# A change to a kernel

A Trainium2 kernel in raw Bass. Each change is traced through the code before it is run; then its result is given, and at the end why.

## The inputs

The reference program's inputs, by name, type and shape:

~~~text
x: float32 [128, 64, 256]
adj: int32 [128, 64, 64]
L0_gnn_W_proj: float32 [256, 256]
L0_gnn_W_att: float32 [8, 64]
L0_gnn_b_att: float32 [8]
L1_gnn_attn_w: float32 [3, 512]
L1_gnn_attn_b: float32 [3]
L1_gnn_W1: float32 [3, 256, 1024]
L1_gnn_b1: float32 [3, 1024]
L1_gnn_W2: float32 [3, 1024, 256]
L1_gnn_b2: float32 [3, 256]
L1_gnn_g1: float32 [3, 256]
L1_gnn_beta1: float32 [3, 256]
L1_gnn_g2: float32 [3, 256]
L1_gnn_beta2: float32 [3, 256]
~~~

## The kernel

This version passes the check below. Parts that the changes do not touch are left out, as marked.

~~~python
from contextlib import ExitStack
import concourse.bass as bass
from concourse import mybir
F32 = mybir.dt.float32
F32R = mybir.dt.float32r
I32 = mybir.dt.int32
ALU = mybir.AluOpType
ACT = mybir.ActivationFunctionType
AX = mybir.AxisListType.X
P = 128
NEG = -1e30
SLOPE = 0.2
EPS = 1e-5
def at_least(eng, sem, value):
    if not isinstance(value, int) or value > 0:
        eng.wait_ge(sem, value)
def pause(eng, sem, value, own):
    if not isinstance(value, int) or value > 0:
        eng.wait_ge(sem, value)
        eng.sem_inc(own, 1)
class Steps:
    def __init__(self, eng, sem, per):
        self.eng, self.sem, self.per, self.base, self.k = eng, sem, per, 0, 0
    def unit(self, n):
        assert self.k in (0, self.per), self.k
        self.base, self.k = n * self.per, 0
    def done(self, instruction):
        self.k += 1
        instruction.then_inc(self.sem, 1)
    def wait(self):
        self.eng.wait_ge(self.sem, self.base + self.k)
def graph_net(nc, x, adj, w_proj, w_att, b_att, attn_w, attn_b, w1, b1, w2, b2, g1, beta1, g2, beta2, out):
    B, N, D = x.shape
    H, K2 = w_att.shape
    HK = K2 // 2
    L, _, F = w1.shape
    NT = B * N // P
    GPT = P // N
    KD = D // P
    CF = F // P
# ... lines 41 to 46 left out
    WC = D + 2 * H
    HC = HK + 1
    RING = 2
# ... lines 50 to 52 left out
    res_d = nc.dram_tensor("first_block_out", (P, NT, D), F32, kind="Internal").ap()
    act_d = nc.dram_tensor("second_block_in", (P, NT, D), F32, kind="Internal").ap()
# ... lines 55 to 57 left out
    with ctx:
        def sb(name, shape, dt=F32, where=None):
            return (where or ctx).enter_context(nc.sbuf_tensor(name, shape, dt))
        def sem(name):
            return ctx.enter_context(nc.semaphore(name))
        bank = [ctx.enter_context(nc.psum_tensor(f"bank{i}", [P, 512], F32)) for i in range(8)]
        ident = sb("ident", [P, P])
        node_of = sb("node_of", [P, N])
        same_graph = sb("same_graph", [P, P])
        minus_half = sb("minus_half", [P, TG])
        w1_hi, w1_lo = (sb(n, [P, L, KD, F], F32R) for n in ("w1_hi", "w1_lo"))
        w2_hi, w2_lo = (sb(n, [P, L, CF, D], F32R) for n in ("w2_hi", "w2_lo"))
        b1_col = sb("b1_col", [P, L, CF])
        g1_row, c1_row, g2_row, beta2_row = (sb(n, [P, L, D]) for n in ("g1_row", "c1_row", "g2_row", "beta2_row"))
        att_row = sb("att_row", [P, L, 2, D])
# ... lines 73 to 75 left out
        wcat_hi, wcat_lo = (sb(n, [P, KD, WC], F32R, where=projection) for n in ("wcat_hi", "wcat_lo"))
        batt_row = sb("batt_row", [P, H], where=projection)
        with setup:
            stage = sb("stage", [P, 2, KD * F], where=setup)
            wcat = sb("wcat", [P, KD, WC], where=setup)
            watt_row = sb("watt_row", [P, 2, H, HK], where=setup)
            prod = sb("prod", [P, H, HK], where=setup)
            b1_raw = sb("b1_raw", [P, L, CF], where=setup)
            g1_col, beta1_col = (sb(n, [P, L, KD], where=setup) for n in ("g1_col", "beta1_col"))
            b2_row = sb("b2_row", [P, L, D], where=setup)
            s_w = [sem(f"stage_loaded{i}") for i in range(2)]
            s_col, s_rows, s_cat = sem("columns_loaded"), sem("rows_loaded"), sem("wcat_loaded")
            s_fill, s_const = sem("consts_filled"), sem("consts_made")
            s_bias, s_scaled = sem("bias_products"), sem("weights_scaled")
            s_hi, s_lo, s_su = sem("weight_hi"), sem("weight_lo"), sem("setup_vector")
            s_b1, s_same = sem("bias_kept"), sem("same_graph_made")
# ... lines 92 to 94 left out
            def _(sp):
                with nc.allow_non_contiguous_dma(reason="small columns"):
                    for k in range(KD):
                        sp.dma_start(wcat[:, k, 0:D], w_proj[k * P:(k + 1) * P, :]).then_inc(s_cat, 16)
                    for i in range(2):
                        sp.dma_start(watt_row[:, i], w_att[:, i * HK:(i + 1) * HK].rearrange("(a h) k -> a h k", a=1)
                                     .broadcast_to([P, H, HK])).then_inc(s_cat, 16)
# ... lines 102 to 104 left out
                    for n, (l, which) in enumerate(JOBS):
                        if n >= 2:
                            sp.wait_ge(s_lo, n - 1 + 1)
                        if which == 1:
                            sp.dma_start(stage[:, n % 2, :].rearrange("p (c f) -> p c f", c=KD),
# ... lines 110 to 114 left out
            def _(pool):
                pool.memset(ident[:], 0.0).then_inc(s_fill, 1)
                pool.memset(node_of[:], 0.0).then_inc(s_fill, 1)
                pool.memset(minus_half[:], -0.5).then_inc(s_const, 1)
                pool.wait_ge(s_fill, 2)
                pool.affine_select(out=ident[:], in_=ident[:], compare_op=ALU.not_equal, fill=1.0, base=0,
# ... lines 121 to 126 left out
                with nc.allow_non_contiguous_dma(reason="broadcast rows"):
                    for l in range(L):
                        for dst, src in ((g1_row, g1), (c1_row, beta1), (g2_row, g2), (beta2_row, beta2), (b2_row, b2)):
                            pool.dma_start(dst[:, l, :], row(src[l], D)).then_inc(s_rows, 16)
                        pool.dma_start(att_row[:, l].rearrange("p a d -> p (a d)"), row(attn_w[l], 2 * D)).then_inc(s_rows, 16)
                    pool.dma_start(attb_row[:], row(attn_b, L)).then_inc(s_rows, 16)
                    pool.dma_start(batt_row[:], row(b_att, H)).then_inc(s_rows, 16)
                pool.wait_ge(s_rows, 16 * (6 * L + 2))
                pool.tensor_tensor(c1_row[:], c1_row[:], b2_row[:], ALU.add).then_inc(s_const, 1)
            @blk.tensor
            def _(pe):
                pe.wait_ge(s_col, 48)
                for l in range(L):
                    n = 2 * l
                    pe.wait_ge(s_w[0], 16 * (l + 1))
                    for c in range(CF):
                        for k in range(KD):
                            mm = pe.matmul(bank[0][:, l * CF + c:l * CF + c + 1],
                                           stage[:, n % 2, k * F + c * P:k * F + (c + 1) * P], beta1_col[:, l, k:k + 1],
                                           start=(k == 0), stop=(k == KD - 1))
                    mm.then_inc(s_bias, 1)
            @blk.scalar
            def _(act):
                act.wait_ge(s_su, 2 * KD * 2)
                act.copy(wcat_hi[:], wcat[:]).then_inc(s_hi, 1)
                for n, (l, which) in enumerate(JOBS):
                    if which == 1:
                        act.wait_ge(s_scaled, (l + 1) * KD)
                        act.copy(w1_hi[:, l].rearrange("p c f -> p (c f)"), stage[:, n % 2, :]).then_inc(s_hi, 1)
                    else:
                        act.wait_ge(s_w[1], 16 * (l + 1))
                        act.copy(w2_hi[:, l].rearrange("p c f -> p (c f)"), stage[:, n % 2, :]).then_inc(s_hi, 1)
            @blk.vector
            def _(dve):
                dve.memset(same_graph[:], 0.0).then_inc(s_same, 1)
                dve.wait_ge(s_same, 1)
                for g in range(GPT):
                    dve.memset(same_graph[g * N:(g + 1) * N, g * N:(g + 1) * N], 1.0).then_inc(s_same, 1)
                dve.wait_ge(s_cat, 16 * (KD + 2))
                done = 0
                for k in range(KD):
                    for i in range(2):
                        if done:
                            dve.wait_ge(s_su, done)
                        dve.tensor_tensor(prod[:], wcat[:, k, 0:D].rearrange("p (h k) -> p h k", h=H), watt_row[:, i],
                                          ALU.mult).then_inc(s_su, 1)
                        dve.wait_ge(s_su, done + 1)
                        dve.tensor_reduce(wcat[:, k, D + i * H:D + (i + 1) * H], prod[:], AX, ALU.add).then_inc(s_su, 1)
                        done += 2
                dve.wait_ge(s_hi, 1)
                dve.tensor_tensor(wcat_lo[:], wcat[:], wcat_hi[:].bitcast(F32), ALU.subtract).then_inc(s_lo, 1)
                dve.wait_ge(s_col, 48)
                for n, (l, which) in enumerate(JOBS):
                    if which == 1:
                        dve.wait_ge(s_bias, l + 1)
                        dve.tensor_tensor(b1_col[:, l], bank[0][:, l * CF:(l + 1) * CF], b1_raw[:, l], ALU.add).then_inc(s_b1, 1)
                        for k in range(KD):
                            w = stage[:, n % 2, k * F:(k + 1) * F]
                            dve.tensor_scalar(w, w, g1_col[:, l, k:k + 1], None, ALU.mult).then_inc(s_scaled, 1)
                        dve.wait_ge(s_scaled, (l + 1) * KD)
                        hi, lo = w1_hi, w1_lo
                    else:
                        hi, lo = w2_hi, w2_lo
                    dve.wait_ge(s_hi, n + 2)
                    dve.tensor_tensor(lo[:, l].rearrange("p c f -> p (c f)"), stage[:, n % 2, :],
                                      hi[:, l].rearrange("p c f -> p (c f)").bitcast(F32), ALU.subtract).then_inc(s_lo, 1)
                dve.wait_ge(s_lo, len(JOBS) + 1)
        first = ExitStack()
        with first:
            XR = 16
            xin = sb("xin", [P, XR, D], where=first)
            adjin = sb("adjin", [P, XR, N], I32, where=first)
            hrelu = sb("hrelu", [P, 2, D], where=first)
            hT_hi, hT_lo = (sb(n, [P, 2, D], F32R, where=first) for n in ("hT_hi", "hT_lo"))
            xh = sb("xh", [P, 4, H, HC], where=first)
            a_src = sb("a_src", [P, 4, H], where=first)
            a_dst = sb("a_dst", [P, 4, H], where=first)
            dst_diag = sb("dst_diag", [P, 2, H, N], where=first)
            no_edge = sb("no_edge", [P, N], where=first)
            masked, scored, leaky, shifted = (sb(n, [P, H, N], where=first) for n in ("masked", "scored", "leaky", "shifted"))
            top, top_s, top_l = (sb(n, [P, H], where=first) for n in ("top", "top_s", "top_l"))
            weights = sb("weights", [P, H, P], where=first)
            weights_T = sb("weights_T", [P, 2, H, P], where=first)
            inv = sb("inv", [P, H], where=first)
            headout = sb("headout", [P, D], where=first)
# ... lines 212 to 222 stand in the diff
            q_mv, q_rs, q_nmr, q_h = sem("q_mean_var"), sem("q_rstd"), sem("q_shift"), sem("q_h")
            q_tr, q_hi, q_lo = sem("q_hT"), sem("q_hT_hi"), sem("q_hT_lo")
# ... lines 225 to 233 stand in the diff
                with eng.Fori(HEAD // 4, NT // 4) as i:
                    for t in range(4):
                        step(i * 4 + t, t)
                for tau in range(NT, NT + LAG):
# ... lines 238 to 243 stand in the diff
                    pause(sp, q_ld, 32 * g, q_own_sp)
                    sp.dma_start(xin[:, part * 4:part * 4 + 4, :], x_v[:, bass.ts(g, 4), :]).then_inc(q_ld, 16)
                    sp.dma_start(adjin[:, part * 4:part * 4 + 4, :], adj_v[:, bass.ts(g, 4), :]).then_inc(q_ld, 16)
                def store_group(g, half):
                    pause(sp, q_res, 4 * g + 4, q_own_sp)
                    pause(sp, q_act, 4 * g + 4, q_own_sp)
                    pause(sp, q_st, 32 * g, q_own_sp)
                    sp.dma_start(res_d[:, bass.ts(g, 4), :], x_res[:, half * 4:half * 4 + 4, :]).then_inc(q_st, 16)
                    sp.dma_start(act_d[:, bass.ts(g, 4), :], x_act[:, half * 4:half * 4 + 4, :]).then_inc(q_st, 16)
                for g in range(4):
                    load_group(g, g)
                with sp.Fori(0, NG // 4 - 1) as i:
                    for part in range(4):
                        store_group(i * 4 + part, part % 2)
                        load_group(i * 4 + (part + 4), part)
                for g in range(NG - 4, NG):
                    store_group(g, g % 2)
                sp.wait_ge(q_st, 32 * NG)
            @blk.tensor
            def _(pe):
                def step(tau, t):
                    T, r = tau - 6, (t - 6)
                    if has(T):
                        pe.wait_ge(q_diag, T + 1)
# ... lines 268 to 289 stand in the diff
                        at_least(pe, q_xh, T - 1)
                        at_least(pe, q_asd, 2 * (T - 1))
                        for k in range(KD):
                            for p, (a, w) in enumerate(((hT_hi, wcat_hi), (hT_hi, wcat_lo), (hT_lo, wcat_hi))):
# ... lines 294 to 306 stand in the diff
                def step(tau, t):
                    T, r = tau - 3, (t - 3)
                    if has(T):
# ... lines 310 to 315 stand in the diff
                        at_least(act, q_ag, T - 1)
# ... lines 317 to 335 stand in the diff
                        at_least(act, q_wt, T)
                        if isinstance(T, int) and T == 0:
                            act.wait_ge(q_zero, 1)
# ... lines 339 to 364 stand in the diff
                        at_least(pool, q_d, T)
                        pool.tensor_tensor(scored[:], masked[:], a_src[:, r % 4, :].unsqueeze(2).broadcast_to([P, H, N]),
                                           ALU.add).then_inc(q_sc, 1)
                    T, r = tau - 5, (t - 5)
                    if has(T):
                        pool.wait_ge(q_asd, 2 * T + 2)
                        at_least(pool, q_bc, T - 1)
                        pool.tensor_tensor(dst_diag[:, r % 2], node_of[:].unsqueeze(1).broadcast_to([P, H, N]),
                                           a_dst[:, r % 4, :].unsqueeze(2).broadcast_to([P, H, N]), ALU.mult).then_inc(q_diag, 1)
                steps(pool, step)
            @blk.vector
# ... lines 376 to 463 stand in the diff
        with second:
            x_cur = sb("x_cur", [P, QG, TG, D], where=second)
            x_fin = sb("x_fin", [P, 2, TG, D], where=second)
            adj_raw = sb("adj_raw", [P, QG, TG, N], I32, where=second)
            mask = sb("mask", [P, QG, TG, N], where=second)
            mask_sum = sb("mask_sum", [P, TG, N], where=second)
            dots = sb("dots", [P, D], where=second)
            s_src, s_dst = (sb(n, [P, TG], where=second) for n in ("s_src", "s_dst"))
            src_b = sb("src_b", [P, TG], where=second)
            diag2 = sb("diag2", [P, TG, N], where=second)
            masked2, scored2, leaky2, shifted2 = (sb(n, [P, TG, N], where=second)
                                                  for n in ("masked2", "scored2", "leaky2", "shifted2"))
            top2, top2_s, top2_l = (sb(n, [P, TG], where=second) for n in ("top2", "top2_s", "top2_l"))
            attn = sb("attn", [P, TG, P], where=second)
            attn_T = sb("attn_T", [P, TG, P], where=second)
            row_sum, row_inv = (sb(n, [P, TG], where=second) for n in ("row_sum", "row_inv"))
            n_tok = sb("n_tok", [P, TG, D], where=second)
            nT_hi, nT_lo = (sb(n, [P, 2, KD, TOK], F32R, where=second) for n in ("nT_hi", "nT_lo"))
            base = sb("base", [P, 2, TG, D], where=second)
            hid = sb("hid", [P, RING, TOK], where=second)
            hid_hi, hid_lo = (sb(n, [P, RING, TOK], F32R, where=second) for n in ("hid_hi", "hid_lo"))
            y_tok = sb("y_tok", [P, 2, TG, D], where=second)
            st_a, st_f = (sb(n, [P, TG, 6], where=second) for n in ("st_a", "st_f"))
            mv_a, mv_f = (sb(n, [P, TG, 2], where=second) for n in ("mv_a", "mv_f"))
            ve_a, ve_f, rs_a, rs_f, nm_a, nm_f = (sb(n, [P, TG], where=second)
                                                  for n in ("ve_a", "ve_f", "rs_a", "rs_f", "nm_a", "nm_f"))
            HID, FF = (bank[0], bank[1]), (bank[2], bank[3])
            SPREAD, ATT_T = bank[4], bank[5]
            AGG = NT_B = (bank[6], bank[7])
            s_in = [sem(f"group_loaded{g}") for g in range(QG)]
            s_res = [sem(f"res_loaded{i}") for i in range(2)]
            s_out = [sem(f"group_stored{i}") for i in range(2)]
            s_own, s_own_sp, s_zero, s_scd = sem("vector_paused"), sem("sync_paused"), sem("attn_zeroed"), sem("scores_leaky")
            s_hid, s_gelu, s_split, s_ff = sem("hidden"), sem("gelu"), sem("hidden_split"), sem("ff_chunk")
            s_y = sem("ff_read")
            s_stf, s_mvf, s_rsf, s_nmf, s_yn = sem("y_stats"), sem("y_mean_var"), sem("y_rstd"), sem("y_shift"), sem("y_norm")
            s_x, s_fin = sem("x_new"), sem("out_ready")
            s_dots, s_dg = sem("dots_done"), sem("dst_diagonal")
            s_spread, s_sc, s_sh, s_at = sem("dst_spread"), sem("score_steps"), sem("shifted_ready"), sem("attn_ready")
            s_atT, s_atk, s_agg = sem("attn_T_ready"), sem("attn_T_kept"), sem("aggregated")
            s_inv, s_u, s_sta, s_mva = sem("row_sums"), sem("residual_a"), sem("a_stats"), sem("a_mean_var")
            s_rsa, s_nma, s_n = sem("a_rstd"), sem("a_shift"), sem("n_ready")
            s_nT, s_nhi, s_nlo, s_base = sem("nT"), sem("nT_hi_ready"), sem("nT_lo_ready"), sem("base_ready")
            blk = second.enter_context(nc.Block())
            def laps(eng, before, lap):
                before()
                with eng.Fori(0, LAPS - 1) as i:
                    lap(i, False)
                lap(LAPS - 1, True)
            def layer_group(s):
                return s % SLOTS // QG, s % QG
            @blk.sync
            def _(sp):
# ... lines 517 to 528 left out
                def refill(i, g, last):
                    if not last:
                        pause(sp, s_u, TG * (i * SLOTS + (L - 1) * QG + g + 1), s_own_sp)
                        load(i + 1, g)
                def put_out(i, g, last):
                    n = i * QG + g
                    pause(sp, s_fin, n + 3, s_own_sp)
                    sp.dma_start(out_v[:, bass.ts(n, TG), :], x_fin[:, g % 2]).then_inc(s_out[g % 2], 16)
                    pause(sp, s_out[g % 2], 16 * (i * (QG // 2) + g // 2 + 1), s_own_sp)
                    if g < 2:
                        load_res(i, g + 2)
                    elif not last:
                        load_res(i + 1, g - 2)
                def lap(i, last):
                    for g in range(3):
                        refill(i, g, last)
                    put_out(i, 0, last)
                    refill(i, 3, last)
                    for g in range(1, QG):
                        put_out(i, g, last)
                laps(sp, before, lap)
            @blk.tensor
            def _(pe):
                pe.sem_inc(s_ff, RING)
# ... lines 553 to 556 left out
                def turn_attn(V, s):
                    pe.wait_ge(s_at, GPT * (V + 1))
                    for t in range(TG):
                        mm = pe.transpose(ATT_T[:, t * P:(t + 1) * P], attn[:, t, :], ident[:])
                    mm.then_inc(s_atT, 1)
                def aggregate(V, s):
                    l, g = layer_group(s)
                    pe.wait_ge(s_atk, V + 1)
                    for t in range(TG):
                        mm = pe.matmul(AGG[t // 2][:, (t % 2) * D:(t % 2 + 1) * D], attn_T[:, t, :], x_cur[:, g, t, :],
                                       start=True, stop=True)
                    mm.then_inc(s_agg, 1)
                def turn_n(V, s):
                    for k in range(KD):
                        if k == 0:
                            pe.wait_ge(s_n, TG * (V + 1))
                        for t in range(TG):
                            mm = pe.transpose(NT_B[k][:, t * P:(t + 1) * P], n_tok[:, t, k * P:(k + 1) * P], ident[:])
                        mm.then_inc(s_nT, 1)
                def hidden(U, s, c):
                    l, g = layer_group(s)
                    if c == 0:
                        pe.wait_ge(s_nlo, KD * (U + 1))
                    pe.wait_ge(s_gelu, CF * U + c + 1)
                    for k in range(KD):
                        for p, (w, a) in enumerate(((w1_hi, nT_hi), (w1_hi, nT_lo), (w1_lo, nT_hi))):
                            mm = pe.matmul(HID[c % 2][:], w[:, l, k, c * P:(c + 1) * P], a[:, s % 2, k, :],
                                           start=(k == 0 and p == 0), stop=(k == KD - 1 and p == 2))
                    mm.then_inc(s_hid, 1)
                def output(U, s, c):
# ... lines 587 to 590 left out
                    for t in range(TG):
                        for p, (a, w) in enumerate(((hid_hi, w2_hi), (hid_hi, w2_lo), (hid_lo, w2_hi))):
                            mm = pe.matmul(FF[t // 2][:, (t % 2) * D:(t % 2 + 1) * D], a[:, c % RING, t * P:(t + 1) * P],
                                           w[:, l, c, :], start=(c == 0 and t % 2 == 0 and p == 0),
                                           stop=(c == CF - 1 and p == 2), skip_group_check=True)
                    mm.then_inc(s_ff, 1)
# ... lines 597 to 602 left out
                def lap(i, last):
                    for s in range(SLOTS):
                        U = i * SLOTS + s
                        nxt, nxt2 = not last or s + 1 < SLOTS, not last or s + 2 < SLOTS
# ... lines 607 to 622 left out
            def _(act):
                act.sem_inc(s_gelu, 2)
                def gelu(U, s, c):
# ... lines 626 to 629 left out
                    act.activation(hid_hi[:, c % RING, :], HID[c % 2][:], ACT.Gelu, bias=b1_col[:, l, c:c + 1]).then_inc(s_gelu, 1)
                def norm_y(U, par, ts):
                    for t in ts:
                        act.wait_ge(s_nmf, U + 1)
                        act.activation(y_tok[:, par, t, :], y_tok[:, par, t, :], ACT.Identity, bias=nm_f[:, t:t + 1],
                                       scale=rs_f[:, t:t + 1]).then_inc(s_yn, 1)
# ... lines 636 to 641 left out
                def keep_attn(V, s):
                    act.wait_ge(s_atT, V + 1)
                    at_least(act, s_agg, V)
                    act.copy(attn_T[:].rearrange("p t i -> p (t i)"), ATT_T[:]).then_inc(s_atk, 1)
                def norm_n(V, s):
                    act.wait_ge(s_nma, V + 1)
                    for t in range(TG):
                        act.activation(n_tok[:, t, :], n_tok[:, t, :], ACT.Identity, bias=nm_a[:, t:t + 1],
                                       scale=rs_a[:, t:t + 1]).then_inc(s_n, 1)
                def split_n(V, s):
                    for k in range(KD):
                        act.wait_ge(s_nT, KD * V + k + 1)
                        act.copy(nT_hi[:, s % 2, k, :], NT_B[k][:]).then_inc(s_nhi, 1)
# ... lines 655 to 680 left out
            def _(pool):
                pool.sem_inc(s_fin, 2)
                pool.sem_inc(s_x, 4)
                def rstd_of(dst, src, wait, count, done):
                    pool.wait_ge(wait, count)
                    pool.tensor_tensor(dst[:], src[:], minus_half[:], ALU.pow).then_inc(done, 1)
                def post(i, s, nxt):
# ... lines 688 to 692 left out
                    pool.tensor_tensor(xg, y, g2_row[:, l].unsqueeze(1).broadcast_to([P, TG, D]), ALU.mult).then_inc(s_x, 1)
# ... lines 694 to 696 left out
                    pool.tensor_tensor(xg, xg, beta2_row[:, l].unsqueeze(1).broadcast_to([P, TG, D]), ALU.add).then_inc(s_x, 1)
                    if l == L - 1:
                        pool.wait_ge(s_x, 2 * U + 6)
                        pool.wait_ge(s_res[g % 2], 16 * (i * (QG // 2) + g // 2 + 1))
                        pool.tensor_tensor(x_fin[:, g % 2], x_fin[:, g % 2], y, ALU.add).then_inc(s_fin, 1)
                def make_base(V, s):
                    l, g = layer_group(s)
                    pool.wait_ge(s_n, TG * (V + 1))
                    pool.tensor_tensor(base[:, s % 2], n_tok[:], g1_row[:, l].unsqueeze(1).broadcast_to([P, TG, D]),
                                       ALU.mult).then_inc(s_base, 1)
                    pool.wait_ge(s_base, 2 * V + 1)
                    pool.tensor_tensor(base[:, s % 2], base[:, s % 2], c1_row[:, l].unsqueeze(1).broadcast_to([P, TG, D]),
                                       ALU.add).then_inc(s_base, 1)
# ... lines 710 to 730 left out
            def _(dve):
                dve.memset(attn[:], 0.0).then_inc(s_zero, 1)
                dve.sem_inc(s_y, TG)
                score = Steps(dve, s_sc, 7)
                def split(U, c):
                    dve.wait_ge(s_gelu, CF * U + c + 3)
                    dve.tensor_tensor(hid_lo[:, c % RING, :], hid[:, c % RING, :], hid_hi[:, c % RING, :].bitcast(F32),
                                      ALU.subtract).then_inc(s_split, 1)
                def take_y(i, s):
# ... lines 740 to 747 left out
                    for t in range(TG):
                        dve.tensor_tensor(y_tok[:, s % 2, t, :], FF[t // 2][:, (t % 2) * D:(t % 2 + 1) * D], base[:, s % 2, t, :],
                                          ALU.add).then_inc(s_y, 1)
                def stats_y(U, s):
                    for t in range(TG):
                        dve.wait_ge(s_y, TG * (U + 1) + t + 1)
                        dve.bn_stats(st_f[:, t, :], y_tok[:, s % 2, t, :]).then_inc(s_stf, 1)
                    pause(dve, s_stf, TG * U + TG, s_own)
                    for t in range(TG):
                        dve.bn_aggr(mv_f[:, t, :], st_f[:, t, :]).then_inc(s_mvf, 1)
                    dve.wait_ge(s_mvf, (TG + 1) * U + TG)
                    dve.tensor_scalar(ve_f[:].unsqueeze(2), mv_f[:, :, 1:2], EPS, None, ALU.add).then_inc(s_mvf, 1)
                def shift_y(U, s):
                    dve.wait_ge(s_rsf, U + 1)
                    dve.scalar_tensor_tensor(nm_f[:].unsqueeze(2), mv_f[:, :, 0:1], -1.0, rs_f[:].unsqueeze(2),
                                             ALU.mult, ALU.mult).then_inc(s_nmf, 1)
                def dots_of(i, s, ts):
# ... lines 765 to 771 left out
                    for t in ts:
                        for j, dst in enumerate((s_src, s_dst)):
                            n = 2 * t + j
                            at_least(dve, s_dots, 8 * V + n)
                            dve.tensor_tensor_reduce(dots[:], x_cur[:, g, t, :], att_row[:, l, j, :], 1.0, 0.0,
                                                     ALU.mult, ALU.add, dst[:, t:t + 1]).then_inc(s_dots, 1)
                def diagonal(i, s):
# ... lines 779 to 782 left out
                    dve.tensor_tensor(diag2[:], node_of[:].unsqueeze(1).broadcast_to([P, TG, N]),
                                      s_dst[:].unsqueeze(2).broadcast_to([P, TG, N]), ALU.mult).then_inc(s_dg, 1)
                    score.unit(V)
                    score.done(dve.tensor_scalar(src_b[:], s_src[:], attb_row[:, l:l + 1], None, ALU.add))
                    if l == 0:
                        score.done(dve.tensor_tensor(mask_sum[:], adj_raw[:, g], node_of[:].unsqueeze(1).broadcast_to([P, TG, N]),
                                                     ALU.add))
                        score.wait()
                        score.done(dve.tensor_scalar(mask[:, g], mask_sum[:], 0.0, NEG, ALU.is_le, ALU.mult))
                        score.wait()
                    else:
                        score.k += 2
                        dve.sem_inc(s_sc, 2)
                def scores(i, s):
                    l, g = layer_group(s)
                    V = i * SLOTS + s
                    score.wait()
# ... lines 800 to 802 left out
                    score.wait()
                    score.done(dve.tensor_reduce(top2[:], masked2[:], AX, ALU.max))
                    dve.tensor_tensor(scored2[:], masked2[:], src_b[:].unsqueeze(2).broadcast_to([P, TG, N]),
                                      ALU.add).then_inc(s_scd, 1)
                    score.wait()
                    score.done(dve.tensor_tensor(top2_s[:], top2[:], src_b[:], ALU.add))
                    dve.wait_ge(s_scd, 2 * V + 1)
                    dve.scalar_tensor_tensor(leaky2[:], scored2[:], SLOPE, scored2[:], ALU.mult, ALU.max).then_inc(s_scd, 1)
                    score.wait()
                    score.done(dve.scalar_tensor_tensor(top2_l[:], top2_s[:], SLOPE, top2_s[:], ALU.mult, ALU.max))
                    score.wait()
                    dve.wait_ge(s_scd, 2 * V + 2)
                    at_least(dve, s_at, GPT * V)
                    dve.tensor_tensor(shifted2[:], leaky2[:], top2_l[:].unsqueeze(2).broadcast_to([P, TG, N]),
                                      ALU.subtract).then_inc(s_sh, 1)
                def sums(V):
                    dve.wait_ge(s_at, GPT * (V + 1))
                    dve.tensor_reduce(row_sum[:], attn[:], AX, ALU.add).then_inc(s_inv, 1)
                    dve.wait_ge(s_inv, 2 * V + 1)
                    dve.reciprocal(row_inv[:], row_sum[:]).then_inc(s_inv, 1)
                def residual(i, s):
# ... lines 824 to 829 left out
                    for t in range(TG):
                        dve.scalar_tensor_tensor(n_tok[:, t, :], AGG[t // 2][:, (t % 2) * D:(t % 2 + 1) * D], row_inv[:, t:t + 1],
                                                 x_cur[:, g, t, :], ALU.mult, ALU.add).then_inc(s_u, 1)
                def stats_n(V):
                    for t in range(TG):
                        dve.wait_ge(s_u, TG * V + t + 1)
                        dve.bn_stats(st_a[:, t, :], n_tok[:, t, :]).then_inc(s_sta, 1)
# ... lines 837 to 920 left out
~~~

## The check

Each version is built for the chip and then run in the instruction-level simulator with its race detector on. The run must end, and the outputs must be finite and agree with the reference within bounds. A version can fail by a data race, a semaphore race, a deadlock, NaN or inf, wrong values, a read of memory that it has not written, or a refusal by the build. The simulator fills memory that was never written with NaN and refuses most reads of bytes that still belong to an earlier tile.

## Change 1, to the kernel above

~~~diff
--- before.py
+++ after.py
@@ -212,11 +212,8 @@
             x_res = sb("x_res", [P, 8, D], where=first)
             x_act = sb("x_act", [P, 8, D], where=first)
             stats = sb("stats", [P, 2, 6], where=first)
-            mv = sb("mv", [P, 4, 2], where=first)
-            rstd = sb("rstd", [P, 4, 1], where=first)
-            nmr = sb("nmr", [P, 4, 1], where=first)
-            mv2, rstd2, nmr2 = (sb(n, [P, 4, k], where=first) for n, k in (("mv2", 2), ("rstd2", 1), ("nmr2", 1)))
-            vare, vare2 = (sb(n, [P, 4, 1], where=first) for n in ("vare", "vare2"))
+            mv = sb("mv", [P, 4, 2, 2], where=first)
+            vare, rstd, nmr = (sb(n, [P, 4, 2], where=first) for n in ("vare", "rstd", "nmr"))
             q_own, q_own_sp, q_ld, q_s, q_vs, q_vh = sem("q_paused"), sem("q_sync_paused"), sem("tiles_loaded"), sem("q_stats"), sem("q_score_steps"), sem("q_heads_steps")
             q_st = sem("first_stored")
             q_zero = sem("first_filled")
@@ -225,9 +222,9 @@
             q_xp, q_xh, q_asd, q_diag = sem("q_proj"), sem("q_xh"), sem("q_src_dst"), sem("q_diag")
             q_bc, q_msk, q_sc, q_d, q_e = sem("q_dst_spread"), sem("q_masked"), sem("q_scored"), sem("q_shifted"), sem("q_weights")
             q_wt, q_ev, q_ag = sem("q_weights_T"), sem("q_weights_T_kept"), sem("q_heads")
-            q_res, q_mv2, q_rs2, q_nmr2, q_act = sem("q_res"), sem("q_mean_var2"), sem("q_rstd2"), sem("q_shift2"), sem("q_act")
+            q_res, q_mean, q_act = sem("q_res"), sem("q_mean"), sem("q_act")
             blk = first.enter_context(nc.Block())
-            HEAD, LAG = 16, 10
+            HEAD, LAG = 16, 11
             def steps(eng, step):
                 for tau in range(HEAD):
                     step(tau, tau)
@@ -238,6 +235,8 @@
                     step(tau, tau)
             def has(T):
                 return not isinstance(T, int) or 0 <= T < NT
+            def counted(S):
+                return not isinstance(S, int) or 0 <= S < NT + 9
             @blk.sync
             def _(sp):
                 def load_group(g, part):
@@ -268,22 +267,22 @@
                         at_least(pe, q_msk, T)
                         pe.matmul(bank[4][:], same_graph[:], dst_diag[:, r % 2].rearrange("p h j -> p (h j)"),
                                   start=True, stop=True).then_inc(q_bc, 1)
+                    T, r = tau - 3, (t - 3)
+                    if has(T):
+                        pe.wait_ge(q_h, T + 1)
+                        at_least(pe, q_lo, T - 1)
+                        for k in range(KD):
+                            mm = pe.transpose(bank[r % 2][:, k * P:(k + 1) * P], hrelu[:, r % 2, k * P:(k + 1) * P], ident[:])
+                        mm.then_inc(q_tr, 1)
                     T, r = tau - 8, (t - 8)
                     if has(T):
                         pe.wait_ge(q_ev, 2 * T + 2)
                         pe.wait_ge(q_xh, T + 1)
-                        at_least(pe, q_res, T)
+                        at_least(pe, q_vh, 2 * T)
                         for h in range(H):
                             mm = pe.matmul(bank[7][:, h * HC:(h + 1) * HC], weights_T[:, r % 2, h, :],
                                            xh[:, r % 4, h, :], start=True, stop=True)
                         mm.then_inc(q_ag, 1)
-                    T, r = tau - 7, (t - 7)
-                    if has(T):
-                        pe.wait_ge(q_e, 2 * T + 2)
-                        at_least(pe, q_ev, 2 * T)
-                        for h in range(H):
-                            mm = pe.transpose(bank[5 + h // 4][:, (h % 4) * P:(h % 4 + 1) * P], weights[:, h, :], ident[:])
-                        mm.then_inc(q_wt, 1)
                     T, r = tau - 4, (t - 4)
                     if has(T):
                         pe.wait_ge(q_lo, T + 1)
@@ -294,13 +293,13 @@
                                 mm = pe.matmul(bank[2 + r % 2][:, 0:WC], a[:, r % 2, k * P:(k + 1) * P], w[:, k, :],
                                                start=(k == 0 and p == 0), stop=(k == KD - 1 and p == 2))
                         mm.then_inc(q_xp, 1)
-                    T, r = tau - 3, (t - 3)
-                    if has(T):
-                        pe.wait_ge(q_h, T + 1)
-                        at_least(pe, q_lo, T - 1)
-                        for k in range(KD):
-                            mm = pe.transpose(bank[r % 2][:, k * P:(k + 1) * P], hrelu[:, r % 2, k * P:(k + 1) * P], ident[:])
-                        mm.then_inc(q_tr, 1)
+                    T, r = tau - 7, (t - 7)
+                    if has(T):
+                        pe.wait_ge(q_e, 2 * T + 2)
+                        at_least(pe, q_ev, 2 * T)
+                        for h in range(H):
+                            mm = pe.transpose(bank[5 + h // 4][:, (h % 4) * P:(h % 4 + 1) * P], weights[:, h, :], ident[:])
+                        mm.then_inc(q_wt, 1)
                 steps(pe, step)
             @blk.scalar
             def _(act):
@@ -310,6 +309,19 @@
                         act.wait_ge(q_tr, T + 1)
                         at_least(act, q_xp, T - 1)
                         act.copy(hT_hi[:, r % 2, :], bank[r % 2][:, 0:D]).then_inc(q_hi, 1)
+                    T, r = tau - 2, (t - 2)
+                    if has(T):
+                        act.wait_ge(q_nmr, T + 1)
+                        at_least(act, q_tr, T - 1)
+                        act.activation(hrelu[:, r % 2, :], xin[:, T % XR, :], ACT.Relu,
+                                       bias=nmr[:, r % 4, 0:1], scale=rstd[:, r % 4, 0:1]).then_inc(q_h, 1)
+                    T, r = tau - 4, (t - 4)
+                    if has(T):
+                        act.wait_ge(q_xp, T + 1)
+                        at_least(act, q_ag, T - 3)
+                        if isinstance(T, int) and T == 0:
+                            act.wait_ge(q_zero, 2)
+                        act.copy(xh[:, r % 4, :, 0:HK], bank[2 + r % 2][:, 0:D].rearrange("p (h k) -> p h k", h=H)).then_inc(q_xh, 1)
                     T, r = tau - 7, (t - 7)
                     if has(T):
                         act.wait_ge(q_wt, T + 1)
@@ -317,19 +329,6 @@
                         for b in range(2):
                             act.copy(weights_T[:, r % 2, 4 * b:4 * b + 4, :].rearrange("p h i -> p (h i)"),
                                      bank[5 + b][:]).then_inc(q_ev, 1)
-                    T, r = tau - 2, (t - 2)
-                    if has(T):
-                        act.wait_ge(q_nmr, T + 1)
-                        at_least(act, q_tr, T - 1)
-                        act.activation(hrelu[:, r % 2, :], xin[:, T % XR, :], ACT.Relu,
-                                       bias=nmr[:, r % 4, :], scale=rstd[:, r % 4, :]).then_inc(q_h, 1)
-                    T, r = tau - 4, (t - 4)
-                    if has(T):
-                        act.wait_ge(q_xp, T + 1)
-                        at_least(act, q_ag, T - 3)
-                        if isinstance(T, int) and T == 0:
-                            act.wait_ge(q_zero, 2)
-                        act.copy(xh[:, r % 4, :, 0:HK], bank[2 + r % 2][:, 0:D].rearrange("p (h k) -> p h k", h=H)).then_inc(q_xh, 1)
                     T, r = tau - 6, (t - 6)
                     if has(T):
                         act.wait_ge(q_d, T + 1)
@@ -339,26 +338,23 @@
                         for g in range(GPT):
                             act.activation(weights[g * N:(g + 1) * N, :, g * N:(g + 1) * N],
                                            shifted[g * N:(g + 1) * N], ACT.Exp).then_inc(q_e, 1)
-                    T, r = tau - 10, (t - 10)
-                    if has(T):
-                        act.wait_ge(q_nmr2, T + 1)
+                    T, r = tau - 11, (t - 11)
+                    if has(T):
+                        act.wait_ge(q_nmr, T + 10)
                         if r % 4 == 0:
                             at_least(act, q_st, 8 * (T - 4))
                         act.activation(x_act[:, T % 8, :],
                                        x_res[:, T % 8, :], ACT.Relu,
-                                       bias=nmr2[:, r % 4, :], scale=rstd2[:, r % 4, :]).then_inc(q_act, 1)
+                                       bias=nmr[:, (r + 1) % 4, 1:2], scale=rstd[:, (r + 1) % 4, 1:2]).then_inc(q_act, 1)
                 steps(act, step)
             @blk.gpsimd
             def _(pool):
                 def step(tau, t):
-                    T, r = tau - 1, (t - 1)
-                    if has(T):
-                        pool.wait_ge(q_mv, 2 * T + 2)
-                        pool.tensor_tensor(rstd[:, r % 4, :], vare[:, r % 4, :], minus_half[:, 0:1], ALU.pow).then_inc(q_rs, 1)
-                    T, r = tau - 9, (t - 9)
-                    if has(T):
-                        pool.wait_ge(q_mv2, 2 * T + 2)
-                        pool.tensor_tensor(rstd2[:, r % 4, :], vare2[:, r % 4, :], minus_half[:, 0:1], ALU.pow).then_inc(q_rs2, 1)
+                    S, r = tau - 1, (t - 1)
+                    if counted(S):
+                        pool.wait_ge(q_mv, S + 1)
+                        at_least(pool, q_act, S - 12)
+                        pool.tensor_tensor(rstd[:, r % 4, :], vare[:, r % 4, :], minus_half[:, 0:2], ALU.pow).then_inc(q_rs, 1)
                     T, r = tau - 6, (t - 6)
                     if has(T):
                         pool.wait_ge(q_msk, T + 1)
@@ -376,88 +372,91 @@
             def _(dve):
                 dve.memset(weights[:], 0.0).then_inc(q_zero, 1)
                 dve.memset(xh[:, :, :, HK:HC], 1.0).then_inc(q_zero, 1)
+                dve.memset(mv[:], 0.0).then_inc(q_zero, 1)
+                dve.wait_ge(q_zero, 3)
                 score = Steps(dve, q_vs, 5)
-                heads = Steps(dve, q_vh, 3)
-                def statistics(tau, t):
-                    T, r = tau - 2, (t - 2)
-                    if has(T):
-                        dve.wait_ge(q_rs, T + 1)
-                        dve.scalar_tensor_tensor(nmr[:, r % 4, :], mv[:, r % 4, 0:1], -1.0, rstd[:, r % 4, :],
-                                                 ALU.mult, ALU.mult).then_inc(q_nmr, 1)
-                    T, r = tau, t
-                    if has(T):
+                heads = Steps(dve, q_vh, 2)
+                def step(tau, t):
+                    scores, r = tau - 6, (t - 6)
+                    if has(scores):
+                        score.unit(scores)
+                        score.done(dve.tensor_scalar(no_edge[:], adjin[:, scores % XR, :], 0.0, NEG, ALU.is_le, ALU.mult))
+                    if has(tau):
                         if t % 4 == 0:
-                            pause(dve, q_ld, 32 * (T // 4 + 1), q_own)
-                        dve.bn_stats(stats[:, 0, :], xin[:, T % XR, :]).then_inc(q_s, 1)
-                        pause(dve, q_s, T + 1, q_own)
-                        dve.bn_aggr(mv[:, r % 4, :], stats[:, 0, :]).then_inc(q_mv, 1)
-                        dve.wait_ge(q_mv, 2 * T + 1)
-                        dve.tensor_scalar(vare[:, r % 4, :], mv[:, r % 4, 1:2], EPS, None, ALU.add).then_inc(q_mv, 1)
-                def step(tau, t):
-                    T, r = tau - 6, (t - 6)
-                    if has(T):
-                        score.unit(T)
-                        score.done(dve.tensor_scalar(no_edge[:], adjin[:, T % XR, :], 0.0, NEG, ALU.is_le, ALU.mult))
+                            pause(dve, q_ld, 32 * (tau // 4 + 1), q_own)
+                        bn = dve.bn_stats(stats[:, 0, :], xin[:, tau % XR, :])
+                    if has(tau - 9):
+                        pause(dve, q_res, tau - 8, q_own)
+                        bn = dve.bn_stats(stats[:, 1, :], x_res[:, (tau - 9) % 8, :])
+                    if counted(tau):
+                        bn.then_inc(q_s, 1)
+                    if has(scores):
                         score.wait()
-                        dve.wait_ge(q_bc, T + 1)
-                        at_least(dve, q_sc, T)
+                        dve.wait_ge(q_bc, scores + 1)
+                        at_least(dve, q_sc, scores)
                         dve.tensor_tensor(masked[:], bank[4][:].rearrange("p (h j) -> p h j", h=H),
                                           no_edge[:].unsqueeze(1).broadcast_to([P, H, N]), ALU.add).then_inc(q_msk, 1)
-                        dve.wait_ge(q_msk, T + 1)
+                    T, r3 = tau - 3, (t - 3)
+                    if has(T):
+                        dve.wait_ge(q_hi, T + 1)
+                        at_least(dve, q_xp, T - 1)
+                        dve.tensor_tensor(hT_lo[:, r3 % 2, :], bank[r3 % 2][:, 0:D], hT_hi[:, r3 % 2, :].bitcast(F32),
+                                          ALU.subtract).then_inc(q_lo, 1)
+                    if has(scores):
+                        dve.wait_ge(q_msk, scores + 1)
                         score.done(dve.tensor_reduce(top[:], masked[:], AX, ALU.max))
-                    statistics(tau, t)
-                    if has(T):
+                    if counted(tau):
+                        pause(dve, q_s, tau + 1, q_own)
+                        for kind, T in ((0, tau), (1, tau - 9)):
+                            if has(T):
+                                last = dve.bn_aggr(mv[:, t % 4, kind, :], stats[:, kind, :])
+                        last.then_inc(q_mean, 1)
+                    if has(scores):
                         score.wait()
                         score.done(dve.tensor_tensor(top_s[:], top[:], a_src[:, r % 4, :], ALU.add))
+                    if counted(tau):
+                        dve.wait_ge(q_mean, tau + 1)
+                        dve.tensor_scalar(vare[:, t % 4].unsqueeze(2), mv[:, t % 4, :, 1:2], EPS, None, ALU.add).then_inc(q_mv, 1)
+                    if has(scores):
                         score.wait()
                         score.done(dve.scalar_tensor_tensor(top_l[:], top_s[:], SLOPE, top_s[:], ALU.mult, ALU.max))
-                        dve.wait_ge(q_sc, T + 1)
+                    S = tau - 2
+                    if counted(S):
+                        dve.wait_ge(q_rs, S + 1)
+                        dve.scalar_tensor_tensor(nmr[:, (t - 2) % 4].unsqueeze(2), mv[:, (t - 2) % 4, :, 0:1], -1.0,
+                                                 rstd[:, (t - 2) % 4].unsqueeze(2), ALU.mult, ALU.mult).then_inc(q_nmr, 1)
+                    if has(scores):
+                        dve.wait_ge(q_sc, scores + 1)
                         score.done(dve.scalar_tensor_tensor(leaky[:], scored[:], SLOPE, scored[:], ALU.mult, ALU.max))
+                    T8 = tau - 8
+                    if has(T8):
+                        heads.unit(T8)
+                        dve.wait_ge(q_ag, T8 + 1)
+                        G = bank[7][:, 0:H * HC].rearrange("p (h k) -> p h k", h=H)
+                        heads.done(dve.reciprocal(inv[:].unsqueeze(2), G[:, :, HK:HC]))
+                    if has(scores):
                         score.wait()
-                        at_least(dve, q_e, 2 * T)
+                        at_least(dve, q_e, 2 * scores)
                         dve.tensor_tensor(shifted[:], leaky[:], top_l[:].unsqueeze(2).broadcast_to([P, H, N]),
                                           ALU.subtract).then_inc(q_d, 1)
-                    T, r = tau - 10, (t - 10)
-                    if has(T):
-                        dve.wait_ge(q_rs2, T + 1)
-                        dve.scalar_tensor_tensor(nmr2[:, r % 4, :], mv2[:, r % 4, 0:1], -1.0, rstd2[:, r % 4, :],
-                                                 ALU.mult, ALU.mult).then_inc(q_nmr2, 1)
-                    T, r = tau - 8, (t - 8)
-                    if has(T):
-                        heads.unit(T)
-                        dve.wait_ge(q_ag, T + 1)
-                        G = bank[7][:, 0:H * HC].rearrange("p (h k) -> p h k", h=H)
-                        heads.done(dve.reciprocal(inv[:].unsqueeze(2), G[:, :, HK:HC]))
+                    if has(T8):
                         heads.wait()
                         heads.done(dve.scalar_tensor_tensor(headout[:].rearrange("p (h k) -> p h k", h=H), G[:, :, 0:HK],
                                                             0.0, inv[:].unsqueeze(2).broadcast_to([P, H, HK]),
                                                             ALU.max, ALU.mult))
-                        heads.wait()
-                        if r % 4 == 0:
-                            at_least(dve, q_st, 8 * (T - 4))
-                        xr = x_res[:, T % 8, :]
-                        dve.tensor_tensor(xr, headout[:], xin[:, T % XR, :], ALU.add).then_inc(q_res, 1)
-                        pause(dve, q_res, T + 1, q_own)
-                        heads.done(dve.bn_stats(stats[:, 1, :], xr))
-                        heads.wait()
-                        dve.sem_inc(q_own, 1)
-                        dve.bn_aggr(mv2[:, r % 4, :], stats[:, 1, :]).then_inc(q_mv2, 1)
-                        dve.wait_ge(q_mv2, 2 * T + 1)
-                        dve.tensor_scalar(vare2[:, r % 4, :], mv2[:, r % 4, 1:2], EPS, None, ALU.add).then_inc(q_mv2, 1)
-                    T, r = tau - 4, (t - 4)
+                    T, r4 = tau - 4, (t - 4)
                     if has(T):
                         dve.wait_ge(q_xh, T + 1)
                         at_least(dve, q_sc, T - 3)
                         at_least(dve, q_diag, T - 3)
-                        X = bank[2 + r % 2]
-                        dve.tensor_tensor(a_src[:, r % 4, :], X[:, D:D + H], batt_row[:], ALU.add).then_inc(q_asd, 1)
-                        dve.tensor_copy(a_dst[:, r % 4, :], X[:, D + H:D + 2 * H]).then_inc(q_asd, 1)
-                    T, r = tau - 3, (t - 3)
-                    if has(T):
-                        dve.wait_ge(q_hi, T + 1)
-                        at_least(dve, q_xp, T - 1)
-                        dve.tensor_tensor(hT_lo[:, r % 2, :], bank[r % 2][:, 0:D], hT_hi[:, r % 2, :].bitcast(F32),
-                                          ALU.subtract).then_inc(q_lo, 1)
+                        X = bank[2 + r4 % 2]
+                        dve.tensor_tensor(a_src[:, r4 % 4, :], X[:, D:D + H], batt_row[:], ALU.add).then_inc(q_asd, 1)
+                        dve.tensor_copy(a_dst[:, r4 % 4, :], X[:, D + H:D + 2 * H]).then_inc(q_asd, 1)
+                    if has(T8):
+                        heads.wait()
+                        if (t - 8) % 4 == 0:
+                            at_least(dve, q_st, 8 * (T8 - 4))
+                        dve.tensor_tensor(x_res[:, T8 % 8, :], headout[:], xin[:, T8 % XR, :], ALU.add).then_inc(q_res, 1)
                 steps(dve, step)
         projection.close()
         second = ExitStack()
~~~

### Trace

1. Diff, in order.
 - Buffers: `mv` becomes [P,4,2,2]; `vare`, `rstd`, `nmr` become [P,4,2]; the separate `mv2`, `vare2`, `rstd2`, `nmr2` go.
 - Semaphores: `q_mean` is new; `q_mv2`, `q_rs2`, `q_nmr2` go. `LAG` is 11; `counted(S)` is 0 <= S < NT+9.
 - PE: order is now 6, 3, 8, 4, 7; the bank 7 wait becomes `q_vh` >= 2T.
 - ACT: order is 3, 2, 4, 7, 6, 11; the last stage waits `q_nmr` >= T+10 and reads column 1.
 - Pool: one `pow` over two columns, waiting on `q_mv` and `q_act`.
 - DVE: `mv` is zeroed, `heads` has 2 steps, and the whole step is interleaved; the second statistics run one step after `x_res` is written.

2. Shapes and legality. `minus_half` is [P,TG]. `ATT_T[:, t * P:(t + 1) * P]` and the whole-bank copy of `P t i` give TG=4, so `[:, 0:2]` fits. The `pow` operands are all [P,2]. `vare[:, t % 4].unsqueeze(2)` is [P,2,1], matching `mv[:, t % 4, :, 1:2]`. `bn_aggr` takes [P,6] and gives [P,2]. ACT's bias and scale are [P,1] slices. Everything Pool touches is SBUF. SBUF growth is a few bytes.

3. Are the statistics counts right at both ends? At tau=0 only kind 0 runs: `bn` increments `q_s` to 1, the pause wants 1, `q_mean` reaches 1, `q_mv` 1. At tau=9 both kinds run, but only the second `bn_stats` and the second `bn_aggr` increment: `q_s`=10, `q_mean`=10, `q_mv`=10. At tau=NT+8 only kind 1 runs (tile NT-1), giving NT+9 each. Pool reaches S=NT+8 at tau=NT+9, and DVE's `nmr` reaches it at tau=NT+10, the last step under LAG=11. ACT's tile NT-1 at tau=NT+10 wants `q_nmr` >= NT+9, exactly the final count.

4. Does ACT read the right slot? Tile T's second statistics are S=T+9, slot (T+9)%4=(T+1)%4, and the code uses `(r + 1) % 4` with r=t-11. At tau=11, T=0, r=0: slot 1, and S=9 is slot 1. In the loop tau=4i+t, so residues agree.

5. Is unwritten memory read? For tau<9, `mv[..., 1, :]` is read by the variance add and by `nmr`. `dve.memset(mv[:], 0.0)` followed by `wait_ge(q_zero, 3)` covers it; variance EPS gives a finite power. In the tail, column 0 holds old finite data that nobody uses. ACT's `q_zero` waits of 1 and 2 are still met by the first two memsets, all on one queue.

6. The first `bn_stats` of a two-kind step has no increment, yet `bn_aggr` kind 0 reads `stats[:, 0]`. Is that a same-engine RAW with no wait? The pause wants `q_s` >= tau+1, which only the second `bn_stats` supplies, since the count was tau. The Trainium skill's PSUM page calls the VectorE queue strict FIFO, and its VectorE page says the next op does not start until the pipe empties, that a missing semaphore leaves a read-after-write unsafe, and that a semaphore or one intervening DVE op removes the stale read. Here both stand between writer and reader: the second `bn_stats` lies between, and its completion is awaited. The same holds for `bn_aggr` kind 0, then kind 1 with `q_mean`, then the variance add. What remains is only how a detector credits the earlier instruction; in-order completion supports it.

7. Reuse of `stats`: the next `bn_stats` follows DVE's wait on `q_mean` of the previous step, whose instructions are the readers. `vare[S%4]`: at step S-2 DVE has waited `q_rs` >= S-3, so Pool's read of S-4 is over.

8. Reuse of `rstd` at S. Column 0's reader is ACT's Relu of S-4. DVE's `q_hi` >= S-2 wait in step S precedes its `q_mv` increment, and `q_hi` descends from `q_tr` and `q_h`. Column 1's reader is ACT tile S-13, covered by `at_least(pool, q_act, S - 12)`. DVE's own read for `nmr` S-4 is covered through `q_nmr` by those ACT readers. `nmr` S is written after `q_rs` >= S+1 and inherits both. At S=13 the Pool wait is 1, tile 0. In the tail after tile NT-1 column 0 has no ACT readers left, and the `q_act` wait still applies.

9. `mv` reuse at step tau: its `nmr` reader ran in step tau-2. In step tau-1 DVE waits on `q_mean` from later instructions of the same FIFO queue, and this holds in the tail too, up to tau=NT+8.

10. Score chain. Five `score.done` calls: `no_edge`, `top`, `top_s`, `top_l`, `leaky`. Waits come at base+1, +2, +3 and +5, each before the reader. The `heads` chain has two: reciprocal, wait +1, `headout`, wait +2, residual. The `unit` assertion sees k=2. `headout` is rewritten after the pause on `q_res` >= tau-8, thus after the previous residual.

11. Bank 7: PE for T waits `q_vh` >= 2T; `headout` of T-1 brings exactly 2T, and both bank 7 readers are in `heads`. Banks 0/1 keep `q_lo` >= T-1, 2/3 keep `q_xh` and `q_asd`, 4 keeps `q_msk`, 5/6 keep `q_ev`. DVE reads 0/1 after `q_hi` and 2/3 after `q_xh`, so it does not meet ACT there.

12. Deadlock, middle step tau=20. PE stage 6 needs `q_diag` 15 (Pool step 19) and `q_msk` 14. PE stage 3 needs `q_h` 18, from ACT step 19 using `nmr` of DVE step 19. ACT hi follows; DVE `masked` needs `q_bc` 15, DVE lo needs `q_hi` 18: both available. DVE `nmr` needs `q_rs` 19, Pool step 19. ACT Relu then runs. PE stage 8 needs `q_ev` 26 (ACT step 19) and `q_vh` 24 (DVE step 19). PE stage 4 needs `q_lo` 17 (DVE step 19). ACT xh follows, then PE stage 7 needs `q_e` 28 (ACT step 19), then ACT stage 7. DVE's reciprocal needs `q_ag` 13 from PE stage 8; `shifted` precedes ACT Exp. DVE stage 4 needs `q_xh` 17, which ACT gives before waiting on `q_d`. No cycle.

13. Stores with the longer lag. At tau=20, T8=12: `q_st` >= 64, groups 0 and 1, tiles to 7. ACT tile 7 is step 18 and needs `q_nmr` 17, S=16, DVE step 18. The load wait at tau=20 is group 5, after store group 1, the same tiles. `x_res` slot T8%8 is freed by those stores. Before `xin` of a group is overwritten, SP waits on `q_res` and `q_act`, which follow the residual read; `adjin` is read earlier still. This closes.

14. `x_res` as written at step tau-1 is read after `pause(dve, q_res, tau - 8, q_own)`: at tau=9 the value is 1. The last step is tau=NT+8, value NT. ACT reads it later through `q_nmr`.

15. Weighing. Counts, slots, banks and the wait graph agree at head, middle and tail. The riskiest new access is `bn_aggr` on `stats[:, 0]`, whose writer has no increment; `pause(dve, q_s, tau + 1, q_own)` behind a later instruction of the same in-order queue closes it. The forecast is a pass, with a small chance of a reported race at that place.

Verdict before the run: it passes the check (chance of passing: 81 in 100).

### Result

The version passed the check.

## Why change 1 passed

A near version failed with a data race:

~~~text
RaceCondition: Single-core race (core 0)
WRITE(rstd) without proper synchronization with prior op READ(rstd) which is Activation instruction #502, but this WRITE is only synchronized with Activation instructions through #501.
Prior Instruction I-1690 : ACT Activation wait:S[first_stored]>=416 out=[dt.float32@x_act_set:[[2048, 128], [1, 256]]] in=[dt.float32@x_res_set:[[2048, 128], [1, 256]], dt.float32@nmr_set+3:[[8, 128], [1, 1]], dt.float32@rstd_set+3:[[8, 128], [1, 1]], 0] func=ActivationFunctionType.Relu  update:S[q_act]++1
[cut]
~~~

From that version to this one:

~~~diff
--- before.py
+++ after.py
@@ -354,4 +354,5 @@
                     if counted(S):
                         pool.wait_ge(q_mv, S + 1)
+                        at_least(pool, q_act, S - 12)
                         pool.tensor_tensor(rstd[:, r % 4, :], vare[:, r % 4, :], minus_half[:, 0:2], ALU.pow).then_inc(q_rs, 1)
                     T, r = tau - 6, (t - 6)
~~~

The risky reuse is `rstd`: four slots now hold both kinds. Pool writes slot S % 4; column 1 of that slot was last read by ACT for tile S-13, and that read brings `q_act` to S-12. `at_least(pool, q_act, S - 12)` asks for exactly that.

The near version lacks only this line. Its message names the pair: Pool's write of `rstd` against Activation #502, the Relu into `x_act`. The wait 416 = 8 * (56 - 4) gives tile 56; `rstd_set+3` is slot 1, column 1, and (56 + 9) % 4 = 1. The write is therefore likely S=69.

In the middle of the run DVE's `q_hi` wait in step S already follows ACT's step S-2, so that read is covered. Once `has(tau - 3)` is false, that wait is gone. Before the `q_mv` increment of step 69, the newest ACT work then reached is likely the Exp of step 67, which stands just before tile 56's Relu: "through #501". This tail reading supposes NT=64. The rule, a write must wait for the slot's last reader on another engine, is shown by the code and the message. `nmr` inherits the order through `q_rs`.

The trace in hindsight. The forecast was right. Step 8 decided it: it found tile S-13 as the column 1 reader and quoted the line that covers it, in the tail too. One remark in step 2 is false: it says that SBUF grows by a few bytes, but the old buffers (`mv` 8, `rstd` 4, `nmr` 4, `mv2` 8, `rstd2` 4, `nmr2` 4, `vare` 4, `vare2` 4) and the new ones (`mv` 16, `vare`, `rstd` and `nmr` 8 each) both come to 40 fp32 values per partition, so their size does not change; the forecast does not rest on it. Step 8 does not say that its `q_hi` wait also covers column 1 until tau = NT+2, so only the tail needs the new line. Step 15 ranks `stats[:, 0]` as riskiest; the near version's run points to `rstd`. Step 12 leaves out the added Pool wait; recounted at tau=20 it asks `q_act` >= 7, tile 6, from ACT step 17, so it closes no cycle. The pass settles step 6's doubt for the detector only; the argument for the chip there rests on the intervening `bn_stats` and the `q_s` wait.

To carry over. When two pipeline stages are merged into one ring of slots, compute the last reader of every column and check the writer's wait against the latest one, again in the drain steps where other stages' waits drop out.
